# A change to a kernel

A Trainium2 kernel in raw Bass. Each change is traced through the code before it is run; then its result is given, and at the end why.

## The inputs

From the reference program:

~~~python
kernel_name = 'mk_conv_seq_d2_conv_nchw64_24d90a'
~~~

The reference program's inputs, by name, type and shape:

~~~text
x: float32 [8, 64, 256, 256]
L0_conv_qk_w: float32 [128, 64]
L0_conv_qk_b: float32 [128]
L0_conv_v_w: float32 [64, 64]
L0_conv_v_b: float32 [64]
L0_conv_out_w: float32 [64, 64]
L0_conv_out_b: float32 [64]
L0_conv_ms1_w: float32 [32, 64, 3, 3]
L0_conv_ms1_b: float32 [32]
L0_conv_ms2_w: float32 [64, 32]
L0_conv_ms2_b: float32 [64]
L0_conv_se1_w: float32 [4, 64]
L0_conv_se1_b: float32 [4]
L0_conv_se2_w: float32 [64, 4]
L0_conv_se2_b: float32 [64]
L0_conv_ln_g: float32 [64]
L0_conv_ln_b: float32 [64]
L0_conv_fc1_w: float32 [64, 64]
L0_conv_fc1_b: float32 [64]
L0_conv_fc2_w: float32 [64, 64]
L0_conv_fc2_b: float32 [64]
L1_conv_w1: float32 [64, 64, 20, 20]
~~~

## The kernel

This version passes the check below. Parts that the changes do not touch are left out, as marked.

~~~python
from contextlib import ExitStack
import numpy as np
import concourse.bass as bass
from concourse import mybir
F32 = mybir.dt.float32
ALU = mybir.AluOpType
ACT = mybir.ActivationFunctionType
AX_X = mybir.AxisListType.X
B, C, H, W = 8, 64, 256, 256
PAIRS = B // 2
WS = 8
STRIPS = H // WS
WIN = W // WS
HALF = W // 2
PX = WS * W
HID = C // 2
# ... lines 17 to 25 left out
CH = 4
BANK = 512
# ... lines 28 to 36 left out
def shape_constants():
    two_pi = 2 * np.pi
    ident = np.eye(128)
    ang = two_pi * np.outer(np.arange(W), np.arange(M)) / W
# ... lines 41 to 52 left out
    inv = (inv.reshape(64, H) @ blur_matrix(H).T) * (0.5 / (H * W))
    inv = np.concatenate([inv, inv], 0)
    keep = np.r_[0:KEPT_LO, W - KEPT_HI:W]
    c = np.cos(two_pi * np.outer(m, np.arange(W)) / W)
    s = np.sin(two_pi * np.outer(m, np.arange(W)) / W)
    invc = np.zeros((64, 2, W))
    invc[0:M1, 0], invc[32:32 + M1, 0], invc[0:M1, 1], invc[32:32 + M1, 1] = c, -s, -s, -c
    invc = (invc @ blur_matrix(W).T)[:, :, keep]
    center = np.eye(C) - 1.0 / C
    return {
        "k_ident": ident, "k_colb": colb, "k_rowb": rowb.reshape(128, -1), "k_inv": inv,
        "k_invc": invc, "k_center": np.concatenate([center, center], 1), "k_blurc": blur_matrix(C).T,
    }
def conv_layer_then_hartley_kernel(nc, t, out):
    x_pair = t["x"].rearrange("(p a) c h w -> p (a c) h w", a=2)
    blur_b = blur_matrix(B)
    comps = nc.dram_tensor("mode_columns", [PAIRS, H, COMP, 2, 2 * C], F32, kind="Internal").ap()
    top = ExitStack()
    with top:
        def keep_sb(name, shape):
            return top.enter_context(nc.sbuf_tensor(name, shape, F32))
        ident = keep_sb("ident", [128, 128])
        g_w = keep_sb("g_w", [128, 128])
# ... lines 76 to 85 stand in the diff
        fc2_b = keep_sb("fc2_b", [128, 1])
        prepare(nc, t, x_pair, locals())
        main(nc, t, x_pair, comps, locals())
        modes_and_output(nc, t, comps, out, blur_b, locals())
def prepare(nc, t, x_pair, keep):
    with ExitStack() as ctx:
        def sb(name, shape):
            return ctx.enter_context(nc.sbuf_tensor(name, shape, F32))
        def sem(name):
            return ctx.enter_context(nc.semaphore(name))
        ident, g_w, g_b = keep["ident"], keep["g_w"], keep["g_b"]
        val_w_all, val_b_all = keep["val_w_all"], keep["val_b_all"]
        conv_w, conv_b, ms2_w = keep["conv_w"], keep["conv_b"], keep["ms2_w"]
        ffn_w, ffn_b, fc2_w, same_w, fc2_b = (keep[k] for k in ("ffn_w", "ffn_b", "fc2_w", "same_w", "fc2_b"))
        PIECE = 32
        PIECES = H // PIECE
        xs = sb("xs", [128, 2, PIECE * W])
        junk = sb("junk", [128, PIECE * W])
# ... lines 104 to 112 left out
        ms1_raw = sb("ms1_raw", [HID, C * 9])
        conv_t = sb("conv_t", [128, 9, HID])
# ... lines 115 to 138 left out
        pD = ctx.enter_context(nc.psum_tensor("pD", [128, BANK], F32))
        weights_in, zeroed, placed = sem("weights_in"), sem("zeroed"), sem("placed")
        piece_in = [sem("piece_in0"), sem("piece_in1")]
        piece_sum = sem("piece_sum")
        dve, pe, act = sem("dve_step"), sem("pe_step"), sem("act_step")
        def vec(name):
            return t[name].rearrange("(c o) -> c o", o=1)
        loads = [
            (ident[:], t["k_ident"]), (center[:], t["k_center"]),
            (bq[:], vec("qk_b")[0:C]), (vb[:], vec("v_b")), (ob[:], vec("out_b")),
            (ms1_raw[:], t["ms1_w"].rearrange("o c kh kw -> o (c kh kw)")),
# ... lines 150 to 155 left out
        for a in range(2):
            lo, hi = a * C, a * C + C
            loads += [
                (wq2[:, a, :], t["qk_w"][0:C, :]), (wk2[:, a, :], t["qk_w"][C:2 * C, :]),
                (vw2[:, a, :], t["v_w"]), (se2_b[lo:hi, :], vec("se2_b")),
                (se1_t[lo:hi, :], t["se1_w"].rearrange("o c -> c o")),
                (se2_t[:, a, :], t["se2_w"].rearrange("o c -> c o")),
                (fc2b_raw[lo:hi, :], vec("fc2_b")),
            ]
            for par in range(2):
                r = par * C + a * HID
                loads += [(conv_b[r:r + HID, :], vec("ms1_b"))]
        late = []
        for a in range(2):
            for par in range(2):
                r = par * C + a * HID
                late += [(ms2_w[r:r + HID, par, a * C:a * C + C], t["ms2_w"].rearrange("o c -> c o"))]
                late += [(fc2_w[a * C:a * C + C, a, par * C:par * C + C], t["fc2_w"].rearrange("o c -> c o")),
                         (same_w[a * C:a * C + C, a, par * C:par * C + C], t["k_ident"][0:C, 0:C])]
        block = ctx.enter_context(nc.Block())
        @block.sync
        def _(sp):
            for q in range(PAIRS * PIECES):
                if q >= 2:
                    sp.wait_ge(piece_sum, q - 1)
                sp.dma_start(xs[:, q % 2, :], x_pair[q // PIECES, :, (q % PIECES) * PIECE:(q % PIECES + 1) * PIECE, :]
                             .rearrange("c h w -> c (h w)")).then_inc(piece_in[q % 2], 16)
        @block.gpsimd
        def _(pool):
            for dst, src in loads:
# ... lines 186 to 191 left out
        def _(sc):
            for q in range(PAIRS * PIECES):
# ... lines 194 to 196 left out
                sc.activation(junk[:], xs[:, q % 2, :], ACT.Copy,
                              accum_out=sums[:, q // PIECES, q % PIECES:q % PIECES + 1]).then_inc(piece_sum, 1)
            sc.wait_ge(pe, 5)
            sc.activation(hidden[:, 0, :], pC[0:SE, 0:PAIRS], ACT.Relu, bias=se1_b[:], scale=1.0 / (H * W))
            sc.activation(hidden[:, 1, :], pB[0:SE, 0:PAIRS], ACT.Relu, bias=se1_b[:], scale=1.0 / (H * W))\
# ... lines 202 to 206 left out
        def _(v):
# ... lines 208 to 212 left out
            for tile in (conv_w, ms2_w, fc2_w, same_w, ffn_w, g_w):
# ... lines 214 to 216 left out
            v.wait_ge(weights_in, 16 * len(loads))
            link(v.tensor_scalar(fc1_g[:], fc1_t[:], ln_g[:], None, ALU.mult))
            link(v.tensor_copy(ln_b_wide[:], ln_b[:].to_broadcast([C, 128])))
            v.wait_ge(pe, 1)
            for a in range(2):
                s = slice(a * C, a * C + C)
                v.tensor_scalar(g_w[s, s], pA[s, 0:C], SCALE, None, ALU.mult)
            v.tensor_scalar(g_b[:], pA[:, 2 * C:2 * C + 1], SCALE, None, ALU.mult)
# ... lines 225 to 243 stand in the diff
            link(v.tensor_copy(obv_wide[:], obv[:].to_broadcast([C, 128])))
            v.wait_ge(pe, 4)
            link(v.tensor_copy(obv_row[:], pD[:, 256:256 + C]))
            v.wait_ge(piece_sum, PAIRS * PIECES)
            link(v.tensor_reduce(gap[:], sums[:], AX_X, ALU.add))
            v.wait_ge(act, 2)
            link(v.tensor_copy(gate_wide[:], gate[0:C].rearrange("c a p -> c (a p)").unsqueeze(2)
                               .to_broadcast([C, 2 * PAIRS, 128])))
            v.wait_ge(pe, 7)
            link(v.tensor_copy(gate_row[:], pA[:, 0:2 * PAIRS * C].rearrange("q (a p c) -> q a p c", a=2, p=PAIRS)))
            for a in range(2):
                s = slice(a * C, a * C + C)
                v.tensor_tensor(val_w_all[s, :, s], gate_row[s, a], vw_plain[s, :].unsqueeze(1)
                                .to_broadcast([C, PAIRS, C]), ALU.mult)
                link(v.tensor_tensor(val_b_all[:, :, s], gate_row[:, a], obv_row[:].unsqueeze(1)
                                     .to_broadcast([128, PAIRS, C]), ALU.mult))
                link(v.tensor_tensor(val_b_all[:, :, s], val_b_all[:, :, s], ms2b_row[:].unsqueeze(1)
                                     .to_broadcast([128, PAIRS, C]), ALU.add))
        @block.tensor
        def _(p):
            def mm(o, l, r, last=False):
                i = p.matmul(o, l, r, start=True, stop=True)
                if last:
                    i.then_inc(pe, 1)
            p.wait_ge(weights_in, 16 * len(loads))
            mm(pA[:, 0:C], wq2[:].rearrange("o a c -> o (a c)"), wk2[:, 0, :])
            mm(pA[:, 2 * C:2 * C + 1], wk2[:].rearrange("o a c -> o (a c)"), bq[:], True)
            raw = ms1_raw[:].rearrange("o (c k) -> o k c", k=9)
            for k in range(9):
                for a in range(2):
                    mm(pB[a * C:a * C + C, k * HID:k * HID + HID], raw[:, k, :], ident[0:HID, 0:HID], k == 8 and a == 1)
            p.wait_ge(dve, 2)
            mm(pD[:, 0:C], center[:], fc1_g[:])
            mm(pD[:, C:2 * C], ln_b_wide[:], fc1_t[:])
            mm(pD[:, 2 * C:3 * C], vw2[:].rearrange("o a c -> o (a c)"), ow_t[:])
            mm(pD[0:C, 3 * C:3 * C + 1], ow_t[:], vb[:], True)
            p.wait_ge(dve, 5)
            mm(pD[:, 256:256 + C], obv_wide[:], ident[0:C, 0:C], True)
            p.wait_ge(dve, 7)
            for a in range(2):
                s = slice(a * C, a * C + C)
                mm((pC, pB)[a][0:SE, 0:PAIRS], se1_t[s, :], gap[s, :], a == 1)
            p.wait_ge(act, 1)
            mm(pC[:, 16:16 + 2 * PAIRS], se2_t[:].rearrange("o a c -> o (a c)"),
               hidden[:].rearrange("c a p -> c (a p)"), True)
            p.wait_ge(dve, 8)
            for i in range(2 * PAIRS):
                mm(pA[:, i * C:i * C + C], gate_wide[:, i, :], ident[0:C, 0:C], i == 2 * PAIRS - 1)
def main(nc, t, x_pair, comps, keep):
    with ExitStack() as ctx:
        def sb(name, shape):
            return ctx.enter_context(nc.sbuf_tensor(name, shape, F32))
        def ps(name):
            return ctx.enter_context(nc.psum_tensor(name, [128, BANK], F32))
        def sem(name):
            return ctx.enter_context(nc.semaphore(name))
        def sems(name, n):
            return [sem(f"{name}{i}") for i in range(n)]
# ... lines 302 to 317 stand in the diff
        hid = sb("hid", [128, 2, 4, HALF])
        x1 = sb("x1", [128, WS, W])
        ff = sb("ff", [128, TILES, 256])
        act_h = sb("act_h", [128, TILES, 128])
        stats = sb("stats", [128, TILES, 2, 6])
        dmean = sb("dmean", [128, TILES, 2])
        msum = sb("msum", [128, TILES, 2])
        dsq = sb("dsq", [128, TILES, 2])
        vare = sb("vare", [128, TILES, 2])
        rstd = sb("rstd", [128, TILES, 2])
        minus_half = sb("minus_half", [128, TILES, 2])
        colb = sb("colb", [128, 2, COMP])
        zs = sb("zs", [128, 2, BANK])
        proj = [ps("proj0"), ps("proj1")]
        wide = [ps("wide0"), ps("wide1")]
        acc = [ps("acc0"), ps("acc1")]
        scr = [ps("scr0"), ps("scr1")]
        x_in = sems("x_in", 2)
# ... lines 336 to 376 stand in the diff
                with sp.Fori(0, STRIPS // 2 - 1) as i:
                    for j in range(2):
                        s = sp.snap(i * 2 + (1 + j))
                        load(pair, s, sp.snap(n0 + s), (1 + j) % 2)
                load(pair, STRIPS - 1, sp.snap(n0 + (STRIPS - 1)), 1, last=True)
        @block.gpsimd
        def _(pool):
            pool.memset(minus_half[:], -0.5)
            def attention(n1):
                for j in range(CH):
                    pool.wait_ge(s_rec[j], n1)
                    pool.tensor_tensor(prob[:, j], prob[:, j], rden[:, j].unsqueeze(2).to_broadcast([128, 8, 64]),
                                       ALU.mult).then_inc(s_nrm[j], 1)
# ... lines 390 to 398 stand in the diff
                    attention(n0)
                    with eng.Fori(0, STRIPS // 2 - 1) as i:
                        for j in range(2):
                            n1 = eng.snap(n0 + i * 2 + (1 + j))
                            attention(n1)
                            feed_forward(eng.snap(n1 - 1))
                    last = eng.snap(n0 + (STRIPS - 1))
                    attention(last)
# ... lines 407 to 410 left out
        def _(sc):
            def attention(n1):
                relu(n1, 0)
                for j in range(CH):
                    sc.wait_ge(g_ps[j], n1)
                    sc.activation(g[:, 8 * j:8 * j + 8].rearrange("c k w -> c (k w)"), proj[j % 2][:],
                                  ACT.Identity, bias=g_b[:]).then_inc(g_sb[j], 1)
                for j in range(CH):
                    sc.wait_ge(s_sub[j], n1)
                    sc.activation(prob[:, j], prob[:, j], ACT.Exp).then_inc(s_exp[j], 1)
                relu(n1, 1)
            def relu(n1, q):
                sc.wait_ge(c_ps[q], n1)
                sc.activation(hid[:, q], wide[q][:].rearrange("c (r w) -> c r w", r=4), ACT.Relu,
                              bias=conv_b[:]).then_inc(c_sb[q], 1)
# ... lines 426 to 441 stand in the diff
                    if r == 0:
                        sc.wait_ge(z_out, m32)
                    sc.activation(zs[0:COMP, r, :], wide[r][0:COMP, :], ACT.Identity)
                    sc.activation(zs[64:64 + COMP, r, :], wide[r][64:64 + COMP, :], ACT.Identity).then_inc(z_sb[r], 1)
            def store(pair, s, m1):
                sc.wait_ge(z_sb[0], m1 + 1)
                sc.wait_ge(z_sb[1], m1 + 1)
                for part in range(2):
                    sc.dma_start(zv[pair, s, part], zs[64 * part:64 * part + COMP].rearrange(
                        "k g (r c) -> k (g r) c", r=4)).then_inc(z_out, 16)
            def whole(pair, s, m1):
                gelu(m1)
                components(m1, sc.snap(m1 * 32))
                store(pair, s, m1)
            sc.sem_inc(z_out, 32)
            sc.sem_inc(z_sb[0], 1)
            sc.sem_inc(z_sb[1], 1)
            with sc.Fori(0, PAIRS) as pair:
                n0 = sc.snap(pair * STRIPS + 1)
                attention(n0)
                transposed(n0)
                with sc.Fori(0, STRIPS // 2 - 1) as i:
                    for j in range(2):
                        s = sc.snap(i * 2 + (1 + j))
                        n1 = sc.snap(n0 + s)
                        m1 = sc.snap(n1 - 1)
                        attention(n1)
                        token_major(m1)
                        transposed(n1)
                        whole(pair, sc.snap(s - 1), m1)
                last = sc.snap(n0 + (STRIPS - 1))
                before = sc.snap(last - 1)
                attention(last)
                token_major(before)
                transposed(last)
                whole(pair, STRIPS - 2, before)
                token_major(last)
                whole(pair, STRIPS - 1, last)
            sc.wait_ge(z_out, 32 * (PAIRS * STRIPS + 1))
# ... lines 481 to 488 stand in the diff
                    v.tensor_tensor(val[:, j], proj[j % 2][:].rearrange("c (r w) -> c r w", r=4),
                                    val_b[:].unsqueeze(1).to_broadcast([128, 4, 128]), ALU.add).then_inc(v_sb[j], 1)
            def softmax(n1):
                for j in range(CH):
                    scores = scr[j % 2][:].rearrange("c (r w) -> c r w", r=8)
                    v.wait_ge(s_ps[j], n1)
                    v.tensor_reduce(mx[:, j], scores, AX_X, ALU.max).then_inc(s_max[j], 1)
                    v.wait_ge(s_max[j], n1)
                    v.tensor_tensor(prob[:, j], scores, mx[:, j].unsqueeze(2).to_broadcast([128, 8, 64]),
                                    ALU.subtract).then_inc(s_sub[j], 1)
                for j in range(CH):
                    v.wait_ge(s_exp[j], n1)
# ... lines 501 to 507 stand in the diff
                        for a in range(2):
                            st = v.bn_stats(stats[:, tl, a, :], ff[:, tl, a * C:a * C + C])
                st.then_inc(stat_ok, 1)
                v.wait_ge(stat_ok, m1)
                v.tensor_tensor(dmean[:], stats[:, :, :, 1], stats[:, :, :, 4], ALU.subtract).then_inc(dm_ok, 1)
                v.tensor_tensor(msum[:], stats[:, :, :, 2], stats[:, :, :, 5], ALU.add).then_inc(dm_ok, 1)
                v.wait_ge(dm_ok, m1 + m1)
                v.scalar_tensor_tensor(out=dsq[:], in0=dmean[:], scalar=0.25, in1=dmean[:], op0=ALU.mult,
                                       op1=ALU.mult).then_inc(q_ok, 1)
                v.tensor_scalar(msum[:], msum[:], 1.0 / C, LN_EPS, ALU.mult, ALU.add).then_inc(ve_ok, 1)
# ... lines 518 to 570 stand in the diff
                return p.matmul(o, l, r, start=start, stop=stop, skip_group_check=True)
            def project(n1):
                for j in range(CH):
                    if j >= 2:
                        p.wait_ge(g_sb[j - 2], n1)
                    p.wait_ge(xw_sb[j], n1)
                    mm(proj[j % 2][:], g_w[:], xw[:, 8 * j:8 * j + 8].rearrange("c k w -> c (k w)")).then_inc(g_ps[j], 1)
                for j in range(CH):
                    if j < 2:
# ... lines 580 to 609 stand in the diff
                    p.wait_ge(s_nrm[j], n1)
                    if j < 2:
                        p.wait_ge(v_sb[j + 2], n1)
                    else:
                        p.wait_ge(t_sb[j - 2], n1)
                    for k in range(4):
# ... lines 616 to 654 stand in the diff
                for r in range(2):
                    for e in range(2):
                        tl = slice(8 * r + e, 8 * r + 8, 2)
# ... lines 658 to 665 stand in the diff
                scores(n1)
                p.wait_ge(z_sb[1], z1)
# ... lines 668 to 679 stand in the diff
                with p.Fori(0, STRIPS // 2 - 1) as i:
# ... lines 681 to 693 stand in the diff
                p.wait_ge(z_sb[0], last)
                p.wait_ge(z_sb[1], last)
                token_major(last, last)
                components(last)
def modes_and_output(nc, t, comps, out, blur_b, keep):
    with ExitStack() as ctx:
        def sb(name, shape):
            return ctx.enter_context(nc.sbuf_tensor(name, shape, F32))
        def sem(name):
            return ctx.enter_context(nc.semaphore(name))
# ... lines 704 to 708 left out
        consts = sem("tail_consts")
        with ExitStack() as c2:
# ... lines 711 to 716 left out
            def _(sp):
                sp.dma_start(rowb[:].rearrange("p a b c d -> p (a b c d)"), t["k_rowb"]).then_inc(consts, 16)
                with sp.Fori(0, PAIRS) as pair:
                    sp.wait_ge(d_ps, pair + 1)
                    for half in range(2):
                        sp.dma_start(comp_in[half][:], comps[pair, half * 128:half * 128 + 128])\
                            .then_inc(loaded[half], 16)
            @block.tensor
            def _(p):
                p.sem_inc(d_ps, 1)
                p.wait_ge(consts, 16)
                with p.Fori(0, PAIRS) as pair:
                    n1 = p.snap(pair + 1)
# ... lines 730 to 749 left out
            def _(v):
                v.sem_inc(d_sb, 1)
                v.sem_inc(u_sb, 1)
                with v.Fori(0, PAIRS) as pair:
                    n1 = v.snap(pair + 1)
# ... lines 755 to 760 left out
                    for a in range(2):
                        at = v.snap(pair * 2 + a)
                        src = banks[2 + a][:, 0:MM].rearrange("c (i j) -> c i j", i=M)
                        dst = xx[:, :, :, bass.ds(at, 1)].rearrange("c i j o -> c i (j o)")
                        v.tensor_copy(dst[0:C], src[0:C])
                        for di, si in ((slice(0, 1), slice(0, 1)), (slice(1, M), slice(M - 1, 0, -1))):
                            for dj, sj in ((slice(0, 1), slice(0, 1)), (slice(1, M), slice(M - 1, 0, -1))):
# ... lines 768 to 772 left out
        with ExitStack() as c2:
            def sb2(name, shape):
                return c2.enter_context(nc.sbuf_tensor(name, shape, F32))
            def sem2(name):
                return c2.enter_context(nc.semaphore(name))
# ... lines 778 to 786 left out
            def _(sp):
                for i in range(M):
                    if i >= 2:
                        sp.wait_ge(w_ok, i - 1)
                    for lo in (0, C):
                        sp.dma_start(wa[i % 2][lo:lo + C], w1[:, :, i, :]).then_inc(w_in[i % 2], 16)
                        sp.dma_start(wn[i % 2][lo:lo + C], w1[:, :, (M - i) % M, :]).then_inc(w_in[i % 2], 16)
            @block.vector
            def _(v):
# ... lines 796 to 803 left out
                v.tensor_scalar(xx[:, 0, 0, :], xx[:, 0, 0, :], fc2_b[:], None, ALU.add).then_inc(bias_ok, 1)
                for i in range(M):
# ... lines 806 to 809 left out
                    v.scalar_tensor_tensor(out=wm[k][:, :, 0:1], in0=wn[k][:, :, 0:1], scalar=sign[:],
                                           in1=wa[k][:, :, 0:1], op0=ALU.mult, op1=ALU.add)
                    v.scalar_tensor_tensor(out=wm[k][:, :, 1:M], in0=wn[k][:, :, M - 1:0:-1], scalar=sign[:],
                                           in1=wa[k][:, :, 1:M], op0=ALU.mult, op1=ALU.add).then_inc(w_ok, 1)
# ... lines 814 to 817 left out
                for s in range(B):
                    if s:
                        v.wait_ge(blur_pass, s)
                    for b in range(B):
# ... lines 822 to 824 left out
                        elif blur_b[b, s] != 0.0:
                            last = v.scalar_tensor_tensor(out=dst, in0=src, scalar=float(blur_b[b, s]), in1=dst,
                                                          op0=ALU.mult, op1=ALU.add)
# ... lines 828 to 839 left out
        with ExitStack() as c2:
            def sb2(name, shape):
                return c2.enter_context(nc.sbuf_tensor(name, shape, F32))
            def sem2(name):
                return c2.enter_context(nc.semaphore(name))
# ... lines 845 to 857 left out
            waited = sem2("waited_tail")
            y_sb, t_ps, t_sb = sem2("y_sb"), sem2("t_ps"), sem2("t_sb")
# ... lines 860 to 874 left out
            def _(sp):
                for dst, src in ((blurc[:], t["k_blurc"]), (inv[:], t["k_inv"]), (invc[:], t["k_invc"])):
                    sp.dma_start(dst, src).then_inc(tail_in, 16)
                with sp.Fori(0, B) as b:
                    n16 = sp.snap(b * GROUPS + 2)
                    for g in range(GROUPS):
                        for hh in range(2):
                            sp.wait_ge(o_sb[hh], n16 + g)
# ... lines 883 to 885 left out
                for hh in range(2):
                    for slot in range(DEEP):
                        sp.wait_ge(stored[hh][slot], 16 * (B * GROUPS // DEEP + 1))
            @block.vector
            def _(v):
# ... lines 891 to 895 left out
                v.sem_inc(o_sb[1], 1)
                for slot in range(DEEP):
                    v.sem_inc(stored[1][slot], 16)
                v.wait_ge(clear, 1)
                with v.Fori(0, B) as b:
                    n1 = v.snap(b + 1)
                    n16 = v.snap(b * GROUPS + 1)
                    v.tensor_copy(ycur[:], yblur[:, bass.ds(b, 1)].rearrange("c o i j -> c (o i) j")).then_inc(y_sb, 1)
                    for c in range(3):
# ... lines 905 to 908 left out
                        last.then_inc(t_sb, 1)
# ... lines 910 to 912 left out
            def _(sc):
                def copy(dst, src):
                    return sc.activation(dst, src, ACT.Identity)
                sc.sem_inc(o_sb[0], 1)
                for slot in range(DEEP):
                    sc.sem_inc(stored[0][slot], 16)
# ... lines 919 to 928 left out
            def _(p):
                p.wait_ge(tail_in, 48)
                p.wait_ge(clear, 1)
                with p.Fori(0, B) as b:
# ... lines 933 to 935 left out
                    p.sem_inc(waited, 1)
                    for c in range(3):
                        if c == 2:
                            p.wait_ge(t_sb, b * 3 + 1)
                            p.sem_inc(waited, 1)
# ... lines 941 to 945 left out
                    p.wait_ge(t_sb, b * 3 + 3)
                    p.sem_inc(waited, 1)
# ... lines 948 to 986 left out
~~~

## The check

Each version is built for the chip and then run in the instruction-level simulator with its race detector on. The run must end, and the outputs must be finite and agree with the reference within bounds. A version can fail by a data race, a semaphore race, a deadlock, NaN or inf, wrong values, a read of memory that it has not written, or a refusal by the build. The simulator fills memory that was never written with NaN and refuses most reads of bytes that still belong to an earlier tile.

## Change 1, to the kernel above

~~~diff
--- before.py
+++ after.py
@@ -76,10 +76,10 @@
         g_b = keep_sb("g_b", [128, 1])
         val_w_all = keep_sb("val_w_all", [128, PAIRS, 128])
         val_b_all = keep_sb("val_b_all", [128, PAIRS, 128])
-        conv_w = keep_sb("conv_w", [128, 12, 128])
+        conv_w = keep_sb("conv_w", [128, 2, 2, 3, HID])
         conv_b = keep_sb("conv_b", [128, 1])
         ms2_w = keep_sb("ms2_w", [128, 2, 128])
-        ffn_w = keep_sb("ffn_w", [128, 256])
+        ffn_w = keep_sb("ffn_w", [128, 128])
         ffn_b = keep_sb("ffn_b", [128, 128])
         fc2_w = keep_sb("fc2_w", [128, 2, 128])
         same_w = keep_sb("same_w", [128, 2, 128])
@@ -225,19 +225,13 @@
             v.tensor_scalar(fc2_b[:], fc2b_raw[:], float(H * W), None, ALU.mult)
             v.wait_ge(pe, 2)
             link(v.tensor_copy(conv_t[:], pB[:, 0:9 * HID].rearrange("c (k o) -> c k o", k=9)))
+            for rp, par, pr, kh in ((1, 0, 0, 0), (0, 0, 1, 1), (1, 0, 1, 2), (0, 1, 0, 0), (1, 1, 0, 1), (0, 1, 1, 2)):
+                s = slice(rp * C, rp * C + C)
+                v.tensor_copy(conv_w[s, par, pr], conv_t[s, 3 * kh:3 * kh + 3, :])
+            v.wait_ge(pe, 3)
             for a in range(2):
                 s = slice(a * C, a * C + C)
-                for par in range(2):
-                    for r in range(4):
-                        kh = r - par
-                        if 0 <= kh < 3:
-                            o = par * C + a * HID
-                            v.tensor_copy(conv_w[s, 3 * r:3 * r + 3, o:o + HID], conv_t[s, 3 * kh:3 * kh + 3, :])
-            v.wait_ge(pe, 3)
-            v.tensor_copy(ffn_w[:, 0:128], ident[:])
-            for a in range(2):
-                s = slice(a * C, a * C + C)
-                v.tensor_copy(ffn_w[s, 128 + a * C:128 + a * C + C], pD[s, 0:C])
+                v.tensor_copy(ffn_w[s, s], pD[s, 0:C])
                 v.tensor_tensor(ffn_b[:, s], pD[:, C:2 * C], fc1b_row[:], ALU.add)
             v.tensor_copy(vw_plain[:], pD[:, 2 * C:3 * C])
             link(v.tensor_tensor(obv[:], pD[0:C, 3 * C:3 * C + 1], ob[:], ALU.add))
@@ -302,16 +296,19 @@
         g_w, g_b, conv_w, conv_b, ms2_w = (keep[k] for k in ("g_w", "g_b", "conv_w", "conv_b", "ms2_w"))
         ffn_w, ffn_b, ident = keep["ffn_w"], keep["ffn_b"], keep["ident"]
         val_w_all, val_b_all = keep["val_w_all"], keep["val_b_all"]
+        IN = 7 * 16
         TILES = PX // 128
-        xt = [sb(f"xt{i}", [128, WS + 2, W + 2]) for i in range(2)]
-        zrow = sb("zrow", [128, W])
+        xt = [sb(f"xt{i}", [128, WS, W]) for i in range(2)]
+        xs = [sb(f"xs{i}", [128, 2, WS // 2 + 2, W + 2]) for i in range(2)]
+        zrow = sb("zrow", [128, 2, W])
         val_w = sb("val_w", [128, 128])
         val_b = sb("val_b", [128, 128])
         g = sb("g", [128, WIN, WS * WS])
         xw = sb("xw", [128, WIN, WS * WS])
+        xz = sb("xz", [128, WIN, 2, WS * WS])
         val = sb("val", [128, CH, 4, 128])
         prob = sb("prob", [128, CH, 8, 64])
-        probT = sb("probT", [128, CH, 4, 128])
+        probT = sb("probT", [128, CH, 4, 2, 128])
         mx = sb("mx", [128, CH, 8])
         den = sb("den", [128, CH, 8])
         rden = sb("rden", [128, CH, 8])
@@ -336,41 +333,49 @@
         consts_in, pads = sem("consts_in"), sem("pads")
         waited = sem("waited")
         pair_w = sem("pair_w")
-        xw_sb = sems("xw_sb", CH)
+        xw_sb, xz_sb = sems("xw_sb", CH), sems("xz_sb", CH)
         g_ps, g_sb = sems("g_ps", CH), sems("g_sb", CH)
         v_ps, v_sb = sems("v_ps", CH), sems("v_sb", CH)
         c_ps, c_sb = sems("c_ps", 2), sems("c_sb", 2)
         s_ps, s_max, s_sub = sems("s_ps", CH), sems("s_max", CH), sems("s_sub", CH)
         s_exp, s_sum, s_rec, s_nrm = sems("s_exp", CH), sems("s_sum", CH), sems("s_rec", CH), sems("s_nrm", CH)
         t_ps, t_sb = sems("t_ps", CH), sems("t_sb", CH)
-        a_ps, x1_sb = sems("a_ps", 2), sems("x1_sb", 2)
+        a_ps, x1_sb = sems("a_ps", CH), sems("x1_sb", CH)
         f_ps, f_sb = sems("f_ps", TILES // 2), sems("f_sb", TILES // 2)
         stat_ok, dm_ok, q_ok, ve_ok, var_ok = sem("stat_ok"), sem("dm_ok"), sem("q_ok"), sem("ve_ok"), sem("var_ok")
         rstd_ok = sem("rstd_ok")
-        hmul, hbias, hact = sem("hmul"), sem("hbias"), sem("hact")
+        hmul, hbias, hact = sem("hmul"), sems("hbias", 2), sem("hact")
         z_ps, z_sb = sems("z_ps", 2), sems("z_sb", 2)
         z_out = sem("z_out")
+        x_rows = t["x"].rearrange("b c (k r) w -> b r c k w", r=2)
+        x_images = t["x"].rearrange("(p a) c h w -> p c a h w", a=2)
         zv = comps.rearrange("p (s r) k m c -> p s m k r c", r=WS)
         block = ctx.enter_context(nc.Block())
         @block.sync
         def _(sp):
             sp.dma_start(colb[:], t["k_colb"]).then_inc(consts_in, 16)
-            sp.wait_ge(pads, 2)
+            sp.wait_ge(pads, 4)
             def load(pair, s, n1, par, first=False, last=False):
-                tile = xt[par]
-                sp.wait_ge(x1_sb[1], n1)
+                sp.wait_ge(x1_sb[CH - 1], n1)
                 r0 = s * WS
+                sp.dma_start(xt[par][:], x_pair[pair, :, bass.ds(r0, WS), :]).then_inc(x_in[par], 16)
+                for a in range(2):
+                    own = x_rows[pair * 2 + a]
+                    sp.dma_start(xs[par][0:C, a, 1:5, 1:W + 1], own[0, :, bass.ds(s * 4, 4), :])\
+                        .then_inc(x_in[par], 16)
+                    sp.dma_start(xs[par][C:128, a, 1:5, 1:W + 1], own[1, :, bass.ds(s * 4, 4), :])\
+                        .then_inc(x_in[par], 16)
+                above, below = xs[par][C:128, :, 0, 1:W + 1], xs[par][0:C, :, 5, 1:W + 1]
                 if first:
-                    sp.dma_start(tile[:, 0, 1:W + 1], zrow[:]).then_inc(x_in[par], 16)
+                    sp.dma_start(above, zrow[C:128]).then_inc(x_in[par], 16)
                 else:
-                    sp.dma_start(tile[:, 0, 1:W + 1], x_pair[pair, :, bass.ds(r0 - 1, 1), :]
-                                 .rearrange("c h w -> c (h w)")).then_inc(x_in[par], 16)
-                sp.dma_start(tile[:, 1:WS + 1, 1:W + 1], x_pair[pair, :, bass.ds(r0, WS), :]).then_inc(x_in[par], 16)
+                    sp.dma_start(above, x_images[pair, :, :, bass.ds(r0 - 1, 1), :].rearrange("c a h w -> c a (h w)"))\
+                        .then_inc(x_in[par], 16)
                 if last:
-                    sp.dma_start(tile[:, WS + 1, 1:W + 1], zrow[:]).then_inc(x_in[par], 16)
+                    sp.dma_start(below, zrow[0:C]).then_inc(x_in[par], 16)
                 else:
-                    sp.dma_start(tile[:, WS + 1, 1:W + 1], x_pair[pair, :, bass.ds(r0 + WS, 1), :]
-                                 .rearrange("c h w -> c (h w)")).then_inc(x_in[par], 16)
+                    sp.dma_start(below, x_images[pair, :, :, bass.ds(r0 + WS, 1), :].rearrange("c a h w -> c a (h w)"))\
+                        .then_inc(x_in[par], 16)
             with sp.Fori(0, PAIRS) as pair:
                 n0 = sp.snap(pair * STRIPS + 1)
                 load(pair, 0, n0, 0, first=True)
@@ -390,9 +395,6 @@
             def feed_forward(m1):
                 pool.wait_ge(var_ok, m1)
                 pool.tensor_tensor(rstd[:], vare[:], minus_half[:], ALU.pow).then_inc(rstd_ok, 1)
-                pool.wait_ge(hmul, m1)
-                pool.tensor_tensor(act_h[:], act_h[:], ffn_b[:].unsqueeze(1).to_broadcast([128, TILES, 128]),
-                                   ALU.add).then_inc(hbias, 1)
             def strips(eng):
                 with eng.Fori(0, PAIRS) as pair:
                     n0 = eng.snap(pair * STRIPS + 1)
@@ -426,16 +428,22 @@
             def transposed(n1):
                 for j in range(CH):
                     sc.wait_ge(t_ps[j], n1)
-                    sc.activation(probT[:, j], proj[j % 2][:].rearrange("c (r w) -> c r w", r=4),
-                                  ACT.Identity).then_inc(t_sb[j], 1)
+                    for e in range(2):
+                        rows = slice(64 * e, 64 * e + 64)
+                        last = sc.activation(probT[rows, j, :, :, rows],
+                                             proj[j % 2][rows].rearrange("c (r o w) -> c r o w", r=4, o=2), ACT.Identity)
+                    last.then_inc(t_sb[j], 1)
             def token_major(m1):
                 for k in range(TILES // 2):
                     sc.wait_ge(f_ps[k], m1)
                     sc.activation(ff[:, 2 * k:2 * k + 2, :], scr[k % 2][:].rearrange("c (r w) -> c r w", r=2),
                                   ACT.Identity).then_inc(f_sb[k], 1)
             def gelu(m1):
-                sc.wait_ge(hbias, m1)
-                sc.activation(act_h[:], act_h[:], ACT.Gelu_apprx_tanh).then_inc(hact, 1)
+                for k in range(2):
+                    tl = slice(k * TILES // 2, (k + 1) * TILES // 2)
+                    sc.wait_ge(hbias[k], m1)
+                    last = sc.activation(act_h[:, tl], act_h[:, tl], ACT.Gelu_apprx_tanh)
+                last.then_inc(hact, 1)
             def components(m1, m32):
                 for r in range(2):
                     sc.wait_ge(z_ps[r], m1)
@@ -481,8 +489,13 @@
         @block.vector
         def _(v):
             v.memset(zrow[:], 0.0).then_inc(pads, 1)
-            v.memset(xt[0][:, :, 0:W + 2:W + 1], 0.0)
-            v.memset(xt[1][:, :, 0:W + 2:W + 1], 0.0).then_inc(pads, 1)
+            for par in range(2):
+                v.memset(xs[par][:, :, :, 0:W + 2:W + 1], 0.0)
+                v.memset(xs[par][0:C, :, 0, :], 0.0)
+                v.memset(xs[par][C:128, :, 5, :], 0.0).then_inc(pads, 1)
+            v.memset(xz[:], 0.0)
+            v.memset(probT[:], 0.0).then_inc(pads, 1)
+            v.wait_ge(pads, 4)
             def values(n1):
                 for j in range(CH):
                     v.wait_ge(v_ps[j], n1)
@@ -501,7 +514,15 @@
                     v.tensor_reduce(den[:, j], prob[:, j], AX_X, ALU.add).then_inc(s_sum[j], 1)
                     v.wait_ge(s_sum[j], n1)
                     v.reciprocal(rden[:, j], den[:, j]).then_inc(s_rec[j], 1)
-            def layer_norm(m1):
+            def with_layer_norm(n1, m1, par):
+                statistics(m1)
+                scaled(m1)
+                residual(n1, par, (0, 1))
+                biased(m1, 0)
+                residual(n1, par, (2,))
+                biased(m1, 1)
+                residual(n1, par, (3,))
+            def statistics(m1):
                 for k in range(TILES // 2):
                     v.wait_ge(f_sb[k], m1)
                     for tl in (2 * k, 2 * k + 1):
@@ -518,53 +539,62 @@
                 v.wait_ge(q_ok, m1)
                 v.wait_ge(ve_ok, m1)
                 v.tensor_tensor(vare[:], dsq[:], msum[:], ALU.add).then_inc(var_ok, 1)
+            def scaled(m1):
                 v.wait_ge(rstd_ok, m1)
                 v.tensor_tensor(act_h[:].rearrange("p t (a c) -> p (t a) c", a=2),
                                 ff[:, :, 128:256].rearrange("p t (a c) -> p t a c", a=2),
                                 rstd[:].unsqueeze(3).to_broadcast([128, TILES, 2, C]), ALU.mult).then_inc(hmul, 1)
-            def residual(n1, par):
-                for q in range(2):
-                    v.wait_ge(a_ps[q], n1)
-                    for odd in range(2):
-                        def at(tile, pad):
-                            c0 = pad + q * HALF
-                            return tile[:, pad:pad + WS, c0:c0 + HALF].rearrange(
-                                "c h (k o w) -> c h k o w", o=2, w=WS)[:, :, :, odd, :]
-                        r = v.tensor_tensor(at(x1, 0), acc[odd][:].rearrange("c (h k w) -> c h k w", h=WS, w=WS),
-                                            at(xt[par], 1), ALU.add)
-                    r.then_inc(x1_sb[q], 1)
-            def reorder(n1, u48, par):
-                v.wait_ge(x_in[par], u48)
+            def biased(m1, k):
+                tl = slice(k * TILES // 2, (k + 1) * TILES // 2)
+                v.wait_ge(hmul, m1)
+                v.tensor_tensor(act_h[:, tl], act_h[:, tl], ffn_b[:].unsqueeze(1).to_broadcast([128, TILES // 2, 128]),
+                                ALU.add).then_inc(hbias[k], 1)
+            def residual(n1, par, chunks):
+                for j in chunks:
+                    v.wait_ge(a_ps[j], n1)
+                    at = slice(64 * j, 64 * j + 64)
+                    v.tensor_tensor(x1[:, :, at], acc[j % 2][:].rearrange("c (h w) -> c h w", h=WS),
+                                    xt[par][:, :, at], ALU.add).then_inc(x1_sb[j], 1)
+            def reorder(n1, loads, par):
+                v.wait_ge(x_in[par], loads)
+                def windows(rows, j):
+                    return xt[par][rows, :, 64 * j:64 * j + 64].rearrange("c h (k w) -> c k h w", w=WS)
                 for j in range(CH):
                     v.tensor_copy(xw[:, 8 * j:8 * j + 8].rearrange("c k (h w) -> c k h w", w=WS),
-                                  xt[par][:, 1:1 + WS, 1 + j * 64:65 + j * 64].rearrange("c h (k w) -> c k h w", w=WS))\
-                        .then_inc(xw_sb[j], 1)
-            def attention(n1, u48, par):
-                reorder(n1, u48, par)
+                                  windows(slice(0, 128), j)).then_inc(xw_sb[j], 1)
+                for j in range(CH):
+                    for a in range(2):
+                        rows = slice(a * C, a * C + C)
+                        last = v.tensor_copy(xz[rows, 8 * j:8 * j + 8, a].rearrange("c k (h w) -> c k h w", w=WS),
+                                             windows(rows, j))
+                    last.then_inc(xz_sb[j], 1)
+            def attention(n1, loads, par):
+                reorder(n1, loads, par)
                 values(n1)
                 softmax(n1)
-            v.sem_inc(x1_sb[1], 2)
-            v.sem_inc(x1_sb[0], 2)
+            for j in range(CH):
+                v.sem_inc(x1_sb[j], 2)
             with v.Fori(0, PAIRS) as pair:
                 n0 = v.snap(pair * STRIPS + 1)
                 v.tensor_copy(val_w[:], val_w_all[:, bass.ds(pair, 1), :].rearrange("c o w -> c (o w)"))
                 v.tensor_copy(val_b[:], val_b_all[:, bass.ds(pair, 1), :].rearrange("c o w -> c (o w)"))\
                     .then_inc(pair_w, 1)
                 v.wait_ge(pair_w, pair + 1)
-                u0 = v.snap(pair * (48 * STRIPS // 2) + 48)
+                u0 = v.snap(pair * (IN * STRIPS // 2) + IN)
                 attention(n0, u0, 0)
-                residual(n0, 0)
+                residual(n0, 0, range(CH))
                 with v.Fori(0, STRIPS // 2 - 1) as i:
                     for j in range(2):
                         n1 = v.snap(n0 + i * 2 + (1 + j))
-                        attention(n1, v.snap(u0 + i * 48 + 48 * j), (1 + j) % 2)
-                        layer_norm(v.snap(n1 - 1))
-                        residual(n1, (1 + j) % 2)
+                        attention(n1, v.snap(u0 + i * IN + IN * j), (1 + j) % 2)
+                        with_layer_norm(n1, v.snap(n1 - 1), (1 + j) % 2)
                 last = v.snap(n0 + (STRIPS - 1))
-                attention(last, v.snap(u0 + 48 * (STRIPS // 2 - 1)), 1)
-                layer_norm(v.snap(last - 1))
-                residual(last, 1)
-                layer_norm(last)
+                attention(last, v.snap(u0 + IN * (STRIPS // 2 - 1)), 1)
+                with_layer_norm(last, v.snap(last - 1), 1)
+                statistics(last)
+                scaled(last)
+                biased(last, 0)
+                biased(last, 1)
         @block.tensor
         def _(p):
             def mm(o, l, r, start=True, stop=True):
@@ -580,30 +610,37 @@
                         p.wait_ge(g_sb[j + 2], n1)
                     else:
                         p.wait_ge(v_sb[j - 2], n1)
-                    for k in range(4):
-                        w = 8 * j + 2 * k
-                        last = mm(proj[j % 2][:, 128 * k:128 * k + 128],
-                                  xw[:, w:w + 2].rearrange("c k w -> c (k w)"),
-                                  val_w[:])
+                    p.sem_inc(waited, 1)
+                    for m in range(2):
+                        for odd in range(2):
+                            for up in range(2):
+                                k = 2 * m + odd
+                                last = mm(proj[j % 2][64 * up:64 * up + 64, 128 * k:128 * k + 128],
+                                          xw[:, 8 * j + 4 * m + 2 * up + odd], val_w[:])
                     last.then_inc(v_ps[j], 1)
             def convolve(n1, par, q):
-                x = xt[par]
-                for r in range(4):
+                for pr in range(2):
                     for dx in range(3):
-                        last = mm(wide[q][:], conv_w[:, 3 * r + dx, :],
-                                  x[:, r:r + 7:2, dx + q * HALF:dx + q * HALF + HALF],
-                                  r == 0 and dx == 0, r == 3 and dx == 2)
+                        for odd in range(2):
+                            for a in range(2):
+                                k = odd + pr
+                                o = 64 * odd + 32 * a
+                                last = mm(wide[q][o:o + HID, :], conv_w[:, odd, pr, dx, :],
+                                          xs[par][:, a, k:k + 4, dx + q * HALF:dx + q * HALF + HALF],
+                                          pr == 0 and dx == 0, pr == 1 and dx == 2)
                 last.then_inc(c_ps[q], 1)
             def scores(n1):
                 for j in range(CH):
                     p.wait_ge(g_sb[j], n1)
+                    p.wait_ge(xz_sb[j], n1)
                     if j >= 2:
                         p.wait_ge(s_sub[j - 2], n1)
                     p.sem_inc(waited, 1)
-                    for k in range(8):
-                        for a in range(2):
-                            lo = a * C
-                            last = mm(scr[j % 2][lo:lo + C, 64 * k:64 * k + 64], g[lo:lo + C, 8 * j + k], xw[lo:lo + C, 8 * j + k])
+                    for k in range(4):
+                        for odd in range(2):
+                            w = 8 * j + 2 * k + odd
+                            last = mm(scr[j % 2][64 * odd:64 * odd + 64].rearrange(
+                                "q (a k s) -> q a k s", a=2, k=4)[:, :, k, :], g[:, w], xz[:, w])
                     last.then_inc(s_ps[j], 1)
             def transposes(n1):
                 for j in range(CH):
@@ -616,39 +653,43 @@
                         last = p.transpose(proj[j % 2][:, 128 * k:128 * k + 128],
                                            prob[:, j, 2 * k:2 * k + 2, :].rearrange("c k s -> c (k s)"), ident[:])
                     last.then_inc(t_ps[j], 1)
-            def combine(n1, q):
-                if q == 0:
-                    p.wait_ge(c_sb[0], n1)
-                    p.wait_ge(c_sb[1], n1)
-                else:
-                    p.wait_ge(x1_sb[0], n1 + 2)
-                for odd in range(2):
-                    bank = acc[odd][:].rearrange("c (h k w) -> c h k w", h=WS, w=WS)
+            def combine(n1):
+                for j in range(CH):
+                    if j == 0:
+                        p.wait_ge(c_sb[0], n1)
+                        p.wait_ge(c_sb[1], n1)
+                    if j >= 2:
+                        p.wait_ge(x1_sb[j - 2], n1 + 2)
+                    bank = acc[j % 2][:].rearrange("c (h w) -> c h w", h=WS)
                     for par in range(2):
-                        mm(bank[:, par:WS:2], ms2_w[:, par, :],
-                           hid[:, q].rearrange("c r (k o w) -> c r k o w", o=2, w=WS)[:, :, :, odd, :],
+                        mm(bank[:, par:WS:2], ms2_w[:, par, :], hid[:, j // 2, :, 64 * (j % 2):64 * (j % 2) + 64],
                            par == 0, False)
-                for j in (2 * q, 2 * q + 1):
                     p.wait_ge(t_sb[j], n1)
                     p.sem_inc(waited, 1)
-                    for k in range(4):
-                        for odd, a in ((0, 0), (1, 1), (1, 0), (0, 1)):
-                            s, c = slice(odd * 64, odd * 64 + 64), slice(a * C, a * C + C)
-                            bank = acc[odd][:].rearrange("c (h k w) -> c h k w", h=WS, w=WS)
-                            last = mm(bank[c, :, 4 * (j % 2) + k, :], val[s, j, k, c], probT[s, j, k, c],
-                                      False, j % 2 == 1 and k == 3)
-                last.then_inc(a_ps[q], 1)
+                    for m in range(2):
+                        for odd in range(2):
+                            for a in range(2):
+                                c = slice(a * C, a * C + C)
+                                o = acc[j % 2][c].rearrange("c (h m u o w) -> c m o u h w", h=WS, m=2, u=2, o=2)
+                                last = mm(o[:, m, odd], val[:, j, 2 * m + odd, c], probT[:, j, 2 * a + m, odd, :],
+                                          False, m == 1 and odd == 1)
+                    last.then_inc(a_ps[j], 1)
             def token_major(m1, n1):
                 for k in range(TILES // 2):
                     if k == 0:
-                        p.wait_ge(x1_sb[0], m1 + 2)
-                        p.wait_ge(x1_sb[1], m1 + 2)
+                        for j in range(CH):
+                            p.wait_ge(x1_sb[j], m1 + 2)
                     if k < 2:
                         p.wait_ge(s_sub[k + 2], n1)
                     else:
                         p.wait_ge(f_sb[k - 2], m1)
                     for e in range(2):
-                        last = mm(scr[k % 2][:, 256 * e:256 * e + 256], x1[:, k, e * HALF:e * HALF + HALF], ffn_w[:])
+                        p.transpose(scr[k % 2][:, 256 * e:256 * e + 128], x1[:, k, e * HALF:e * HALF + HALF], ident[:])
+                    for e in range(2):
+                        for up in range(2):
+                            q = slice(64 * up, 64 * up + 64)
+                            last = mm(scr[k % 2][q, 256 * e + 128:256 * e + 256],
+                                      x1[:, k, e * HALF + 64 * up:e * HALF + 64 * up + 64], ffn_w[:])
                     last.then_inc(f_ps[k], 1)
             def components(m1):
                 p.wait_ge(hact, m1)
@@ -658,8 +699,8 @@
                         mm(wide[r][0:COMP, :], colb[:, e, :], ff[:, tl, 0:128], e == 0, e == 1)
                         last = mm(wide[r][64:64 + COMP, :], colb[:, e, :], act_h[:, tl, :], e == 0, e == 1)
                     last.then_inc(z_ps[r], 1)
-            def attention(n1, u48, par, z1):
-                p.wait_ge(x_in[par], u48)
+            def attention(n1, loads, par, z1):
+                p.wait_ge(x_in[par], loads)
                 p.wait_ge(z_sb[0], z1)
                 convolve(n1, par, 0)
                 project(n1)
@@ -668,12 +709,12 @@
                 convolve(n1, par, 1)
             def finish(n1):
                 transposes(n1)
-                combine(n1, 0)
-                combine(n1, 1)
+                combine(n1)
             p.wait_ge(consts_in, 16)
+            p.wait_ge(pads, 4)
             with p.Fori(0, PAIRS) as pair:
                 n0 = p.snap(pair * STRIPS + 1)
-                u0 = p.snap(pair * (48 * STRIPS // 2) + 48)
+                u0 = p.snap(pair * (IN * STRIPS // 2) + IN)
                 p.wait_ge(pair_w, pair + 1)
                 attention(n0, u0, 0, n0)
                 finish(n0)
@@ -681,13 +722,13 @@
                     for j in range(2):
                         n1 = p.snap(n0 + i * 2 + (1 + j))
                         m1 = p.snap(n1 - 1)
-                        attention(n1, p.snap(u0 + i * 48 + 48 * j), (1 + j) % 2, m1)
+                        attention(n1, p.snap(u0 + i * IN + IN * j), (1 + j) % 2, m1)
                         token_major(m1, n1)
                         finish(n1)
                         components(m1)
                 last = p.snap(n0 + (STRIPS - 1))
                 before = p.snap(last - 1)
-                attention(last, p.snap(u0 + 48 * (STRIPS // 2 - 1)), 1, before)
+                attention(last, p.snap(u0 + IN * (STRIPS // 2 - 1)), 1, before)
                 token_major(before, last)
                 finish(last)
                 components(before)
~~~

### Trace

1. Hunks in order.
 - Keep: `conv_w` becomes [128,2,2,3,HID] and `ffn_w` [128,128].
 - Prepare: six `conv_w` copies; `ffn_w[s, s]`.
 - Main buffers: `xt` loses its padding; new `xs`, `xz`; `zrow` and `probT` grow.
 - Semaphores: new `xz_sb`; `a_ps`, `x1_sb` of size 4; `hbias` of size 2.
 - SP: seven DMAs per load, `pads` 4.
 - Pool: the bias add leaves.
 - ACT: `transposed` writes diagonal blocks; `gelu` runs in halves.
 - DVE: new memsets, `with_layer_norm`, `biased`, `residual` by chunk, `xz` copies.
 - PE: values, convolve, scores, combine, token_major; counts 48 to `IN`=112.

2. Convolution weights. `xs` slot k in 1..4 holds strip row 2(k-1)+rp. For odd=0, slot i+pr gives at pr=0, rp=1 row 2i-1 (kh 0), and at pr=1 rows 2i (kh 1) and 2i+1 (kh 2). For odd=1, slot i+1 gives rows 2i, 2i+1 (kh 0, 1), and slot i+2 with rp=0 gives row 2i+2 (kh 2). These are the six tuples. The two remaining blocks must be zero: `for tile in (conv_w, ms2_w, fc2_w, same_w, ffn_w, g_w)` is the zeroing loop, its body left out.

3. Convolve output. `o = 64 * odd + 32 * a` starts at 0, 32, 64, 96, with 32 partitions and 4x128=512 columns, one bank. The Trainium skill's TensorE page allows an output start at 0/32/64/96. The four groups interleave in one bank, but its PSUM page makes the zero region bank by quadrant, so each `start` clears its own quadrant only. `conv_b` uses the same offsets. Closed.

4. Space in main, bytes per partition: xt 16384, xs 24768, zrow 2048, val_w/val_b 1024, g+xw 16384, xz 16384, val 8192, prob 8192, probT 16384, hid 4096, x1 8192, ff 16384, act_h 8192, zs 4096, small tiles about 2.5 KiB. That is near 150 KiB, plus roughly 11 KiB of printed kept tiles. It is far below 208 KiB.

5. Loads. One `xt`, four own-row and two border DMAs give 7*16=112=`IN`. Pair 0: strip 0 waits par0 >= 112; i=0,j=0 waits par1 >= 112; i=0,j=1 waits par0 >= 224; strip 31 waits par1 >= 112+112*15=1792, its sixteenth load. Pair 1 starts at 1792+112. Row slices reach s*4+4=128 of 128 at s=31; `r0 + WS` is not read there because of `last`. Shapes [64,4,256] and [64,2,256] match.

6. Reuse of `xt` and `xs`. SP waits `x1_sb[CH - 1] >= n1`, and the start value 2 makes that the residual of strip n1-2. Convolve's reads precede `c_ps`, `c_sb`, combine, `a_ps[3]`, then that increment. Closed.

7. Attention layout. Scores puts window 8j+2k+odd on partitions 64*odd with columns a*256+k*64+s; `xz` masks image a through its rows. Transpose index 2a+m gives partitions (u, key) and columns (odd, query) for window 8j+4m+2u+odd. Values puts the same window at partitions 64*up, slot 2m+odd. `transposed` fills only the diagonal u block, so the contraction over 128 partitions separates the two windows; `v.memset(probT[:], 0.0)` supplies the zeros. The output view [64,u,h,w] puts column 8*(4m+2u+o)+w in row h. Correct.

8. Combine flags. `par == 0` starts and clears the bank's bits; `par` 1 overwrites the clear odd rows; later matmuls add. For j=2 and 3, `x1_sb[j - 2] >= n1 + 2` guards `acc`; j=0 and 1 follow token_major's waits on all four `x1_sb` of the previous strip.

9. Could `with_layer_norm` deadlock? Residual 0 and 1 precede `biased(m1, 0)`; PE chunks 2 and 3 need only residual 0 and 1. ACT reaches `gelu` after `transposed(n1)`, and PE waits `hact` only after `finish(n1)`. Pool needs `var_ok` alone. The final strip calls `statistics`, `scaled` and both `biased`. No cycle. Removing the Pool add is matched by `hbias[k]` and the DVE's own `v.wait_ge(hmul, m1)`.

10. token_major. The transposes fill scr columns 256e..+128 and the two 64-row matmuls fill the next 128 with block-diagonal `ffn_w`. All 512 columns on 128 partitions are written before `f_ps`.

11. Setup memsets. `pads` receives 1, then 1 per par, then 1: total 4, and SP, DVE and PE wait for 4. ACT's `probT` writes follow PE's wait through `t_ps`. The `xz` copies follow `v.wait_ge(pads, 4)`, a DVE wait on the DVE's own memset.

12. Are the memsets of `xs` disjoint? `v.memset(xs[par][:, :, :, 0:W + 2:W + 1], 0.0)` writes columns 0 and 257 of all slots on all partitions. `v.memset(xs[par][0:C, :, 0, :], 0.0)` writes slot 0, columns 0..257, partitions 0..63. They share columns 0 and 257 of slot 0. `v.memset(xs[par][C:128, :, 5, :], 0.0)` shares slot 5's columns 0 and 257 on partitions 64..127. No semaphore stands between the three; only the last increments `pads`. The replaced `xt` memsets did not overlap.

13. Does the DVE's own order cover this? The Trainium skill's VectorE page says the drain between operations is not a visibility fence, and that a same-engine read-after-write needs a semaphore; it does not say the same of two writes. Its TensorE page calls the queue strict FIFO, which is issue order. The printed DVE code waits between its dependent operations (`s_max`, `s_sum`, `hmul`, `dm_ok`), and step 11's wait orders a write after a write on this same engine. The overlapping `xs` memsets have no such wait. The stored value is 0.0 either way, so the fault can show only in the race detector.

14. Weighing: indices, counts and waits close for the attention, convolution and residual paths. The one unordered pair of accesses is the overlapping `xs` memsets, at the very start of main on every schedule. Whether the detector exempts two writes of one engine is not settled, so a pass stays possible. The forecast is a data race at those memsets.

Verdict before the run: it fails with a data race (chance of passing: 42 in 100).

### Result

The version failed with a data race.

~~~text
RaceCondition: Single-core race (core 0)
WRITE(xs0) without proper synchronization with prior op WRITE(xs0) which is DVE instruction #39, but this WRITE is only synchronized with DVE instructions through #37.
Prior Instruction I-1011 : DVE Memset out=[dt.float32@xs0_set:[[3096, 128], [258, 12], [257, 2]]] mode=Const constant=0 
Current Instruction I-1012 : DVE Memset out=[dt.float32@xs0_set:[[3096, 64], [1548, 2], [1, 258]]] mode=Const constant=0 
~~~

## Trying a fix

Step 12 found this fault. Prior `I-1011`, DVE instruction #39, is the column memset over 128 partitions and 12 slots of `xs0`. Current `I-1012` zeroes slot 0 on 64 partitions, all 258 columns, but is synchronized only through #37. Columns 0 and 257 overlap; the `C:128` memset repeats the slip at slot 5. Disjoint writes cure both.

~~~diff
--- before.py
+++ after.py
@@ -492,6 +492,6 @@
             for par in range(2):
                 v.memset(xs[par][:, :, :, 0:W + 2:W + 1], 0.0)
-                v.memset(xs[par][0:C, :, 0, :], 0.0)
-                v.memset(xs[par][C:128, :, 5, :], 0.0).then_inc(pads, 1)
+                v.memset(xs[par][0:C, :, 0, 1:W + 1], 0.0)
+                v.memset(xs[par][C:128, :, 5, 1:W + 1], 0.0).then_inc(pads, 1)
             v.memset(xz[:], 0.0)
             v.memset(probT[:], 0.0).then_inc(pads, 1)
~~~

The column memset keeps columns 0 and 257 of every slot; the row memsets now take only columns 1 to 256, so no byte is written twice and none stays unwritten. `pads` still reaches 4 and no space is added. The printed `wm` writes already interleave strided columns without a wait, which suggests exact overlap tests. The remaining risk is a second race or wrong value that this early stop hid in the large rewrite. Chance of passing: 80 in 100.

The patched version passed the check.

The passing run confirms the narrowed memsets with the rest of the change in place; the patched version was not run on a chip. The patch cures the overlap for both `xs` tiles and both border slots. It adds no wait and gives up no part of the change. The slot 5 hunk was not tested alone. The printed code shows no other place to mend. "12 slots" means two images of six slots each.

## Why change 1 failed

The rule, from the message, is that two overlapping writes on DVE need synchronization between them even though they share a queue. Before the change, one memset cleared the padding columns of each `xt` tile and the border rows came by DMA, so no two of these memsets met.

Every memset stores 0.0, so either landing order leaves the same bytes; later users wait on `pads`. By the code, only the checker objects.

The trace in hindsight. The trace's forecast of a data race was right. Step 12 decided it by intersecting the memset regions; steps 13 and 14 left open whether two writes on one engine are exempt, and the message settles that they are not. Step 14's "one unordered pair" undercounts: as step 12 shows, each `xs` tile has two overlaps, at slot 0 and at slot 5. Step 2 rested partly on the zeroing loop's left-out body. The patched version's pass supports the paths closed in steps 5 to 10 in the simulator.

To carry over. When padding is cleared by several memsets on the Vector engine, intersect their regions, corners included; in this check two overlapping writes on that engine need a wait or an explicit drain between them even with equal values on one queue.
